# A change to a kernel

A Trainium2 kernel in raw Bass. Each change is traced through the code before it is run; then its result is given, and at the end why.

## The inputs

The reference program's inputs, by name, type and shape:

~~~text
L0_attn_hidden_states: float32 [1, 1024, 256]
L0_attn_ln1_w: float32 [256]
L0_attn_W_in: float32 [256, 770]
L0_attn_conv_w: float32 [4, 512]
L0_attn_conv_b: float32 [512]
L0_attn_dt_bias: float32 [2]
L0_attn_A_log: float32 [2]
L0_attn_D: float32 [2]
L0_attn_norm_w: float32 [256]
L0_attn_W_out: float32 [256, 256]
L0_attn_ln2_w: float32 [256]
L0_attn_w1: float32 [256, 1024]
L0_attn_w3: float32 [256, 1024]
L0_attn_w2: float32 [1024, 256]
L0_ffn_factors: float32 [8, 256, 256]
L0_ffn_bias: float32 [256]
L1_attn_W_Q: float32 [32, 256, 64]
L1_attn_W_K: float32 [8, 256, 64]
L1_attn_W_V: float32 [8, 256, 64]
L1_attn_W_O: float32 [8, 64, 256]
L1_ffn_gate_w: float32 [8, 256]
L1_ffn_w1: float32 [8, 704, 256]
L1_ffn_w3: float32 [8, 704, 256]
L1_ffn_w2: float32 [8, 256, 704]
~~~

## The kernel

This version passes the check below. Parts that the changes do not touch are left out, as marked.

~~~python
from contextlib import ExitStack
import numpy as np
import concourse.bass as bass
from concourse import mybir
F32 = mybir.dt.float32
BF16 = mybir.dt.bfloat16
I32 = mybir.dt.int32
U32 = mybir.dt.uint32
ALU = mybir.AluOpType
ACT = mybir.ActivationFunctionType
AX_X = mybir.AxisListType.X
P = 128
T = 1024
TT = T // P
D = 256
KD = D // P
GT = 4
GROUPS = TT // GT
GW = GT * P
EPS = 1e-5
# ... lines 21 to 27 left out
HEADS = 8
# ... lines 29 to 32 left out
E = 8
I = 704
IH = I // 2
IB = (I + P - 1) // P
# ... lines 37 to 51 stand in the diff
        def sem(name):
            return ctx.enter_context(nc.semaphore(name))
        def view(tensor, start, *dims):
            n = int(np.prod(dims))
            a = tensor[:, start:start + n]
            if len(dims) == 2:
                return a.rearrange("p (a b) -> p a b", a=dims[0])
            if len(dims) == 3:
                return a.rearrange("p (a b c) -> p a b c", a=dims[0], b=dims[1])
            return a
        early = sb("early", 2 * E * KD * I)
        mid = sb("mid", E * IB * D)
        at = 0
# ... lines 65 to 80 left out
        at = 0
# ... lines 82 to 91 left out
        state = view(mid, at, 2, H_SSD, P); at += 2 * H_SSD * P
        assert at <= E * IB * D
        qT = view(mid, 0, QB, T)
        kT = view(mid, QB * T, QB, T)
        v_sb = view(mid, 2 * QB * T, TT, QKV)
# ... lines 97 to 112 stand in the diff
        eaT = view(work, at, 2, IB, P); at += 2 * IB * P
        ey = view(work, at, 2, D); at += 2 * D
        assert at <= 7 * 1024
        cst = sb("cst", N_CONST)
        ident, le_m, gt_m, lt_m, ones = (cst[:, c:c + P] for c in (C_IDENT, C_LE, C_GT, C_LT, C_ONES))
        iota = cst[:, C_IOTA:C_IOTA + 24]
        small = sb("small", N_SMALL)
        bias_sb = sb("bias_sb", D)
        gate_t = sb("gate_sb", KD * E); gate_sb = view(gate_t, 0, KD, E)
        ident_b = sb("ident_b", P, BF16)
        neg_s = sb("neg_s", H_SSD * P, BF16)
        neg_a = sb("neg_a", P, BF16)
        stats_t = sb("stats", TT * 6); stats = view(stats_t, 0, TT, 6)
        mv_t = sb("mv", TT * 2); mv = view(mv_t, 0, TT, 2)
# ... lines 127 to 133 stand in the diff
        dec_t = sb("dec", 2 * TT * H_SSD)
        dec = view(dec_t, 0, 2, TT, H_SSD)
        nmax = sb("nmax", TT * HEADS)
# ... lines 137 to 150 stand in the diff
        s_small, s_const, s_win, s_mixw, s_ffnw = (sem(n) for n in (
            "small_loaded", "const_loaded", "win_loaded", "wout_loaded", "ffnw_loaded"))
# ... lines 153 to 159 stand in the diff
            "variance", "rstd", "normalised", "transposed", "feature_major"))
        s_var2, s_rstd2 = sem("variance2"), sem("rstd2")
        s_proj, s_evac, s_conv, s_xbc = (sem(n) for n in ("in_proj", "in_evac", "conv_tap", "conv_silu"))
        s_dtp, s_dtv, s_dta = sem("dt_proj"), sem("dt_vector"), sem("dt_scalar")
        s_decp, s_dec, s_dd = sem("decay_sum"), sem("decay_exp"), sem("decay_dt")
        s_ramp, s_front_tr, s_front_seg, s_front_g = (sem(n) for n in (
            "ramp", "chunk_transposed", "segments", "bc_product"))
        s_tok, s_exp, s_mt, s_ce, s_ddx = (sem(n) for n in ("chunk_tokens", "decays", "mt", "ce", "ddx"))
        s_y, s_st, s_state, s_yg, s_sq, s_ss = (sem(n) for n in (
            "y_sum", "state_sum", "state", "y_gated", "y_squared", "square_sum"))
        s_yv, s_yr = sem("y_variance"), sem("y_rstd")
        s_wn = sem("wout_scaled")
        s_mo, s_r2 = sem("mixer_out"), sem("mixer_residual")
        s_xr = sem("x_plus_residual")
        s_gu, s_sg, s_fa, s_fo, s_x1 = (sem(n) for n in (
            "ffn_gate_up", "ffn_silu", "ffn_act", "ffn_out", "x1"))
        s_fsum, s_wqsum = sem("factors_summed"), sem("wq_summed")
        s_xb, s_mx, s_x2 = sem("x_plus_bias"), sem("mixing"), sem("x2")
        s_qkv, s_qa, s_qd = sem("qkv"), sem("qkv_scalar"), sem("qkv_vector")
        s_sc, s_max, s_pr, s_pt, s_pT, s_pv = (sem(n) for n in (
# ... lines 180 to 194 stand in the diff
            g, j = divmod(q, 12)
            if j < 4:
                return qT[:, j, g * GW:(g + 1) * GW], float(DH) ** -0.5
            if j < 8:
# ... lines 199 to 201 left out
        PH_MIX, PH_FFN, PH_FAC, PH_ATT, PH_MOE = range(5)
        IN_FILLS = [(g, fb) for g in range(GROUPS) for fb in range(2, 6)] + [(g, fb) for g in range(GROUPS)
                                                                            for fb in range(2)]
        LAST = TILES_MAX - 1
        @block.sync
        def _(sp):
            xv = x_in.rearrange("(t p) d -> p t d", p=P)
            for g in range(GROUPS):
                sp.dma_start(x[:, g * GT:(g + 1) * GT, :], xv[:, g * GT:(g + 1) * GT, :]).then_inc(s_x[g], 16)
            sp.dma_start(win_sb, w_in.rearrange("(k p) n -> p k n", p=P)).then_inc(s_win, 16)
            sp.dma_start(wout_sb, w_out.rearrange("(k p) n -> p k n", p=P)).then_inc(s_mixw, 16)
            sp.dma_start(fac_sb, factors).then_inc(s_fac, 16)
            sp.dma_start(wq_sb, wq).then_inc(s_wq, 16)
            sp.dma_start(fw13, f_w13).then_inc(s_ffnw, 16)
# ... lines 216 to 224 stand in the diff
            sp.wait_ge(s_x1, TT)
            sp.dma_start(wo_sb, wo.rearrange("(c p) n -> p c n", p=P)).then_inc(s_wo, 16)
            sp.wait_ge(s_qa, GROUPS * 6)
            sp.wait_ge(s_qd, GROUPS * 6)
# ... lines 229 to 250 stand in the diff
            sp.wait_ge(s_out, TT * 16)
        @block.gpsimd
        def _(pool):
            n_pool = [0]
            def link(ins):
                n_pool[0] += 1
# ... lines 257 to 265 stand in the diff
                return a.unsqueeze(2).broadcast_to([P, H_SSD, P])
            def rstds(ph, g):
                pool.wait_ge(s_var, GROUPS * ph + g + 1)
                c = slice(g * GT, (g + 1) * GT)
                nc.gpsimd.tensor_tensor(rstd[:, c], veps[:, c], mhalf[:, c], ALU.pow).then_inc(s_rstd, 1)
                if ph == PH_MIX:
                    pool.wait_ge(s_var2, g + 1)
                    nc.gpsimd.tensor_tensor(rstd2[:, c], veps2[:, c], mhalf[:, c],
# ... lines 274 to 279 stand in the diff
            nc.gpsimd.tensor_scalar(fac_sb[:, 0], fac_sb[:, 0], float(1.0 / np.sqrt(RANK)), None,
                                    ALU.mult).then_inc(s_fsum, 1)
            for c in range(TT):
                b = c % 2
# ... lines 284 to 287 left out
                nc.gpsimd.tensor_tensor(by_head(ramp[:, b]), le_m.unsqueeze(1).broadcast_to([P, H_SSD, P]),
                                        along(dts[1][:, c, :]), ALU.mult).then_inc(s_ramp, 1)
# ... lines 290 to 295 left out
                if c < TT - 1:
                    nc.gpsimd.tensor_tensor(by_head(ddx[:, b]), tok[:, b, 0:P].unsqueeze(1).broadcast_to([P, H_SSD, P]),
                                            along(dts[2][:, c, :]), ALU.mult).then_inc(s_ddx, 1)
                if c > 0:
                    pool.wait_ge(s_exp, c + 1)
                    nc.gpsimd.tensor_tensor(by_head(ce[:, b]), cv[:, 2:4, c * P:(c + 1) * P],
                                            by_head(decays[:, b, 2 * P:]), ALU.mult).then_inc(s_ce, 1)
            pool.wait_ge(s_yv, 1)
            nc.gpsimd.tensor_tensor(rstd2[:, :], veps2[:, :], mhalf[:, :], ALU.pow).then_inc(s_yr, 1)
            for g in range(GROUPS):
                rstds(PH_FFN, g)
            for t in range(TT):
                pool.wait_ge(s_r2, t + 1)
                nc.gpsimd.tensor_tensor(x[:, t, :], x[:, t, :], xn[:, t, :], ALU.add).then_inc(s_xr, 1)
            pool.wait_ge(s_wq, 16)
            for r in range(1, QH):
                ins = nc.gpsimd.tensor_tensor(wq_sb[:, 0], wq_sb[:, 0], wq_sb[:, r], ALU.add)
                if r < QH - 1:
                    link(ins)
            ins.then_inc(s_wqsum, 1)
            pool.wait_ge(s_gate, 32)
            for g in range(GROUPS):
                rstds(PH_FAC, g)
# ... lines 319 to 343 stand in the diff
            def link(ins):
                n_act[0] += 1
                ins.then_inc(s_act, 1)
                act.wait_ge(s_act, n_act[0])
            def feature_major(ph, g, scale_col=None):
                act.wait_ge(s_tr, GROUPS * ph + g + 1)
                for k in range(KD):
                    dst = hT[:, k, g * GW:(g + 1) * GW]
                    if scale_col is None:
                        last = nc.scalar.copy(dst, ps[:, k, :])
                    else:
                        last = nc.scalar.activation(dst, ps[:, k, :], ACT.Copy,
                                                    scale=small[:, scale_col + k:scale_col + k + 1])
                last.then_inc(s_hT, 1)
            act.dma_start(cst[:, 0:P], const_in[:, 0:P]).then_inc(s_ident, 16)
            act.dma_start(small[:, :], small_in).then_inc(s_small, 16)
            act.dma_start(cst[:, P:], const_in[:, P:]).then_inc(s_const, 16)
# ... lines 361 to 364 left out
            def projected(q):
# ... lines 366 to 370 left out
                else:
                    c = fb - 2
                    nc.scalar.copy(xpad[:, c, TAPS - 1 + g * GW:TAPS - 1 + (g + 1) * GW], bank)
                    last = nc.scalar.activation(
                        cv[:, c, g * GW:(g + 1) * GW], bank, ACT.Identity,
                        scale=small[:, C_CONVW + 4 * c + 3:C_CONVW + 4 * c + 4],
                        bias=small[:, C_CONVB + c:C_CONVB + c + 1])
# ... lines 378 to 426 left out
            for q in range(0, GROUPS * 12, 2):
# ... lines 428 to 430 left out
                dst, scale = qkv_dst(q)
                nc.scalar.activation(dst, ps[:, 2 + q % 6, :], ACT.Copy, scale=scale).then_inc(s_qa, 1)
            def attend(u):
# ... lines 434 to 439 left out
                nc.scalar.activation(probs[u % 4][:, 0:w], src, ACT.Exp, bias=nmax[:, u:u + 1],
                                     accum_out=psums[:, u:u + 1]).then_inc(s_pr, 1)
            def probs_feature_major(u):
# ... lines 443 to 446 left out
                nc.scalar.copy(pT[u % 4][:, 0:w],
                               ps[:, 4:6, :].rearrange("p a b -> p (a b)")[:, 0:w]).then_inc(s_pT, 1)
            def z_feature_major(i):
                act.wait_ge(s_pv, (i + 1) * HEADS // 2)
# ... lines 451 to 467 stand in the diff
                nc.scalar.activation(eg, ps[:, 0:2, 0:IH], ACT.Silu).then_inc(s_esg, 1)
            def expert_aT(i, b):
                act.wait_ge(s_eat, i + 1)
                nc.scalar.copy(eaT[:, b, 0:4, :].rearrange("p a b -> p (a b)"), ps[:, 4, :]).then_inc(s_eaa, 1)
            def expert_y(i, b, first=False):
                act.wait_ge(s_ey, i + 1)
# ... lines 474 to 481 stand in the diff
                expert_aT(i, i)
                expert_silu(i + 1)
                expert_y(i, i, first=True)
            with act.Fori(1, LAST // 2) as j:
# ... lines 486 to 492 left out
        def _(dve):
            n_dve = [0]
            def link(ins):
                n_dve[0] += 1
                ins.then_inc(s_dve, 1)
                dve.wait_ge(s_dve, n_dve[0])
            V = nc.vector
            def variances(ph, src, g):
                for t in range(g * GT, (g + 1) * GT):
                    if ph == PH_FFN:
                        dve.wait_ge(s_r2, t + 1)
                    elif ph == PH_FAC:
# ... lines 505 to 512 stand in the diff
                    ins = V.bn_aggr(mv[:, t, :], stats[:, t, :])
                link(ins)
                c = slice(g * GT, (g + 1) * GT)
                if ph == PH_FFN:
                    link(V.tensor_tensor(veps2[:, c], mv[:, c, 0], mv[:, c, 0], ALU.mult))
                    V.scalar_tensor_tensor(veps[:, c], mv[:, c, 1], EPS, veps2[:, c], ALU.add,
                                           ALU.add).then_inc(s_var, 1)
                else:
                    V.tensor_scalar(veps[:, c], mv[:, c, 1], EPS, None, ALU.add).then_inc(s_var, 1)
            def normalise(ph, src, g):
                dve.wait_ge(s_rstd, GROUPS * ph + g + 1)
                for t in range(g * GT, (g + 1) * GT):
                    if ph > 0:
                        dve.wait_ge(s_tr, GROUPS * (ph - 1) + g + 1)
                    if ph == PH_FFN:
                        V.tensor_scalar(hh[:, t, :], src[:, t, :], rstd[:, t:t + 1], None,
                                        ALU.mult).then_inc(s_hh, 1)
                    else:
                        V.tensor_scalar(hh[:, t, :], src[:, t, :], mv[:, t, 0:1], rstd[:, t:t + 1],
                                        ALU.subtract, ALU.mult).then_inc(s_hh, 1)
# ... lines 533 to 535 left out
            for g in range(GROUPS):
                c = slice(g * GT, (g + 1) * GT)
                dve.wait_ge(s_rstd, g + 1)
                link(V.tensor_tensor(veps2[:, c], rstd[:, c], rstd[:, c], ALU.mult))
                link(V.tensor_tensor(veps2[:, c], veps2[:, c], mv[:, c, 1], ALU.mult))
                V.tensor_scalar(veps2[:, c], veps2[:, c], EPS, None, ALU.add).then_inc(s_var2, 1)
            for g in range(GROUPS):
# ... lines 543 to 545 left out
                for t in range(g * GT, (g + 1) * GT):
                    V.tensor_scalar(hh[:, t, :], x[:, t, :], mv[:, t, 0:1], rstd2[:, t:t + 1],
                                    ALU.subtract, ALU.mult).then_inc(s_hh, 1)
# ... lines 549 to 611 left out
            for c in range(TT):
# ... lines 613 to 625 left out
                for h in range(H_SSD):
                    ins = V.scalar_tensor_tensor(
# ... lines 628 to 671 left out
            for q in range(1, GROUPS * 12, 2):
                dve.wait_ge(s_qkv, q + 1)
                dst, scale = qkv_dst(q)
                V.tensor_scalar(dst, ps[:, 2 + q % 6, :], scale, None, ALU.mult).then_inc(s_qd, 1)
            def row_max(u):
# ... lines 677 to 679 left out
                V.tensor_reduce(nmax[:, u:u + 1], src, AX_X, ALU.max, negate=True).then_inc(s_max, 1)
            def normalised(u):
                w = (u // HEADS + 1) * P
                dve.wait_ge(s_pr, u + 1)
                V.reciprocal(pinv[:, u:u + 1], psums[:, u:u + 1]).then_inc(s_pinv, 1)
                dve.wait_ge(s_pinv, u + 1)
                V.tensor_scalar(probs[u % 4][:, 0:w], probs[u % 4][:, 0:w], pinv[:, u:u + 1], None,
                                ALU.mult).then_inc(s_pn, 1)
# ... lines 688 to 757 stand in the diff
                V.tensor_tensor(ea[:, b].rearrange("p (a c) -> p a c", a=2), eg, ps[:, 2:4, 0:IH],
                                ALU.mult).then_inc(s_ea, 1)
# ... lines 760 to 765 stand in the diff
                V.tensor_copy(eaT[0:ILAST, b, 5, :], ps[0:ILAST, 5, P:2 * P]).then_inc(s_ead, 1)
            expert_xT(0, 0)
            expert_xT(1, 1)
# ... lines 769 to 774 left out
            expert_xT(LAST, 0)
            expert_aT(LAST - 2, 0)
            expert_act(LAST - 1, 1)
            expert_aT(LAST - 1, 1)
# ... lines 779 to 788 stand in the diff
            mm = nc.tensor.matmul
            def transposes(ph, g):
                if ph or g:
                    pe.wait_ge(s_hT, GROUPS * ph + g)
                for t in range(g * GT, (g + 1) * GT):
                    pe.wait_ge(s_hh, TT * ph + t + 1)
                    for k in range(KD):
                        last = nc.tensor.transpose(ps[:, k, (t % GT) * P:(t % GT + 1) * P],
                                                   hh[:, t, k * P:(k + 1) * P], ident)
                last.then_inc(s_tr, 1)
# ... lines 799 to 801 left out
            pe.wait_ge(s_const, 16)
            pe.wait_ge(s_win, 16)
            for q, (g, fb) in enumerate(IN_FILLS):
                if q < 2 * CONV_BLOCKS and q % CONV_BLOCKS == 0:
                    pe.wait_ge(s_hT, g + 1)
# ... lines 807 to 821 left out
            mm(ps[:, 6, 16:32], ones, da, start=True, stop=True).then_inc(s_decp, 1)
# ... lines 823 to 844 left out
            def back(c):
# ... lines 846 to 941 left out
            pe.wait_ge(s_qa, GROUPS * 6)
            pe.wait_ge(s_qd, GROUPS * 6)
# ... lines 944 to 955 left out
            def probs_transposed(u):
# ... lines 957 to 960 left out
                for j in range(i + 1):
                    last = nc.tensor.transpose(ps[:, 4 + j // 4, (j % 4) * P:(j % 4 + 1) * P],
                                               probs[u % 4][:, j * P:(j + 1) * P], ident)
                last.then_inc(s_pt, 1)
            def attended(m):
# ... lines 966 to 972 stand in the diff
                        last = mm(ps[h * DH:(h + 1) * DH, 6 + i % 2, pair * P:(pair + 1) * P],
                                  v_sb[:, j, n * DH:(n + 1) * DH], pT[(2 * m + h) % 4][:, j * P:(j + 1) * P],
                                  start=(j == 0), stop=(j == i))
                last.then_inc(s_pv, 1)
            def attention_out(i):
                pe.wait_ge(s_zT, i + 1)
                for c in range(QB):
# ... lines 980 to 1008 stand in the diff
                    last = nc.tensor.transpose(ps[:, 7, k * P:(k + 1) * P], xs[:, b, k * P:(k + 1) * P], ident)
                last.then_inc(s_ext, 1)
            def expert_up(i, b):
                e = nc.tensor.value_load(eid[0:1, bass.ds(i, 1)], min_val=0, max_val=E - 1)
# ... lines 1013 to 1028 left out
            def expert_down(i, b, first=False):
# ... lines 1030 to 1032 left out
                if not first:
                    pe.wait_ge(s_eyc, i)
                we = ew2[:, bass.ds(e, 1), :].rearrange("p e (c n) -> p (e c) n", c=IB)
                for c in range(IB):
                    w = min(P, I - c * P)
# ... lines 1038 to 1044 stand in the diff
            expert_up(0, 0)
            pe.wait_ge(s_e2, (E + 1) * 16)
            def body(i, b, first=False):
                pe.wait_ge(s_exT, i + 2)
# ... lines 1049 to 1063 left out
def constants():
# ... lines 1065 to 1067 left out
    c[:, C_LE:C_LE + P] = r[:, None] <= r[None, :]
    c[:, C_GT:C_GT + P] = r[:, None] > r[None, :]
    c[:, C_LT:C_LT + P] = r[:, None] < r[None, :]
    c[:, C_ONES:C_ONES + P] = 1.0
# ... lines 1072 to 1077 stand in the diff
    from concourse.bass_utils import run_bass_kernel_spmd as run
    a = {k: np.asarray(v) for k, v in inputs.items()}
    def cols(v, n):
        return v.reshape(n, P).T
    def chunks(w):
        return w.reshape(w.shape[0] // P, P, w.shape[1]).transpose(1, 0, 2)
    small = np.concatenate(
# ... lines 1085 to 1088 left out
        axis=1)
# ... lines 1090 to 1121 left out
        args.append(nc.dram_tensor(name, v.shape, mybir.dt.from_np(v.dtype), kind="ExternalInput").ap())
# ... lines 1123 to 1126 left out
~~~

## The check

Each version is built for the chip and then run in the instruction-level simulator with its race detector on. The run must end, and the outputs must be finite and agree with the reference within bounds. A version can fail by a data race, a semaphore race, a deadlock, NaN or inf, wrong values, a read of memory that it has not written, or a refusal by the build. The simulator fills memory that was never written with NaN and refuses most reads of bytes that still belong to an earlier tile. The race detector takes semaphore waits and drains, with what follows from them, as order. Queue order serves between TensorE's matmuls and transposes, except in the row-tile case below; on another engine it does not order a compute instruction's write after an earlier compute instruction's read, whatever the distance. It also counts as data races, when nothing orders them, two engines on one PSUM bank and 32-partition quadrant, reads included; two matmuls from different row tiles of one tiling mode into one bank and quadrant; and two Pool instructions in which different Q7 cores both read or both write the same 16 partitions, the cores being counted from each operand's start partition. A wait on an engine's compute instruction covers its earlier compute instructions. Most reads of SBUF or PSUM bytes last written under another tensor's name are refused, padding included.

## Change 1, to the kernel above

~~~diff
--- before.py
+++ after.py
@@ -37,15 +37,18 @@
 ILAST = I - (IB - 1) * P
 TOP = 2
 TILES_MAX = TOP * T // P + E - 1
+SLOT_TILES = E * TT + 1
+SLOT_W = D + 2
 MASK = -1.0e30
 C_LN1, C_NORM, C_LN2, C_CONVW, C_CONVB, C_DTB, C_ALOG, C_D = 0, 2, 4, 6, 22, 26, 28, 30
 N_SMALL = 32
 C_IDENT, C_LE, C_GT, C_LT, C_ONES, C_NEGS, C_NEGA, C_IOTA = 0, 128, 256, 384, 512, 640, 768, 896
-N_CONST = C_IOTA + 24
+C_TOKEN = C_IOTA + 24
+N_CONST = C_TOKEN + TT + 1
 def build(nc, x_in, small_in, const_in, w_in, w_out, f_w13, f_w2, factors, ffn_bias, wq, wk, wv, wo,
           gate, m_w1, m_w3, m_w2, m_w2t, out):
-    slots_in = nc.dram_tensor("expert_in", [TILES_MAX * P, D], F32, kind="Internal").ap()
-    slots_out = nc.dram_tensor("expert_out", [TILES_MAX * P, D], F32, kind="Internal").ap()
+    slots_in = nc.dram_tensor("expert_in", [SLOT_TILES * P, SLOT_W], F32, kind="Internal").ap()
+    slots_out = nc.dram_tensor("expert_out", [TOP * T + P, D], F32, kind="Internal").ap()
     with ExitStack() as ctx:
         def sb(name, cols, dt=F32):
             return ctx.enter_context(nc.sbuf_tensor(name, [P, cols], dt))
@@ -97,16 +100,18 @@
         ew2 = view(mid, 0, E, IB * D)
         x_t = sb("x", TT * D); x = view(x_t, 0, TT, D)
         xn_t = sb("xn", TT * D); xn = view(xn_t, 0, TT, D)
-        hh_t = sb("hh", TT * D); hh = view(hh_t, 0, TT, D)
+        hh_t = sb("hh", TT * SLOT_W)
+        slot_rows = view(hh_t, 0, TT, SLOT_W); hh = slot_rows[:, :, 0:D]
         hT_t = sb("hT", KD * T); hT = view(hT_t, 0, KD, T)
         work = sb("work", 7 * 1024)
+        routed_T = view(hT_t, 1024, 2, KD * P)
         probs = [work[:, b * 1024:(b + 1) * 1024] for b in range(3)] + [hT_t[:, 0:1024]]
         pT = [work[:, 3072:4096], work[:, 4096:5120], xn_t[:, 0:1024], xn_t[:, 1024:2048]]
         zT = view(work, 5120, QB, P)
         wo_sb = view(work, 6144, QB, D)
         sgate = [view(work, 0, GW), view(work, GW, GW)]
         at = 0
-        xs = view(work, at, 2, D); at += 2 * D
+        xs = view(work, at, 2, SLOT_W); at += 2 * SLOT_W
         xsT = view(work, at, 2, KD, P); at += 2 * D
         eg = view(work, at, 2, IH); at += I
         ea = view(work, at, 2, I); at += 2 * I
@@ -127,7 +132,7 @@
         veps = sb("veps", TT); rstd = sb("rstd", TT)
         veps2 = sb("veps2", TT); rstd2 = sb("rstd2", TT)
         mhalf = sb("mhalf", TT)
-        zero = sb("zero", D)
+        pad = sb("pad", SLOT_W)
         dts_t = sb("dts", 10 * TT * H_SSD)
         dts = [view(dts_t, i * TT * H_SSD, TT, H_SSD) for i in range(10)]
         ea_log = sb("ea_log", H_SSD)
@@ -137,14 +142,23 @@
         psums = sb("psums", TT * HEADS)
         pinv = sb("pinv", TT * HEADS)
         rt_t = sb("rt", 8 * TT * E)
-        rt = [view(rt_t, i * TT * E, TT, E) for i in range(8)]
+        prob_e, top_v, chosen = (view(rt_t, i * TT * E, TT, E) for i in range(3))
+        onehot = view(rt_t, 3 * TT * E, TT, TOP, E)
+        slot_e = view(rt_t, 5 * TT * E, TT, TOP, E)
+        rank_e = view(rt_t, 7 * TT * E, TT, E)
+        base_e = view(dts_t, 0, TT + 1, E)
         rs_t = sb("rs", 12 * TT)
         rs = [rs_t[:, i * TT:(i + 1) * TT] for i in range(12)]
+        top_f = view(rs_t, 8 * TT, TT, TOP)
+        slot_f = view(rs_t, 10 * TT, TT, TOP)
         top_i_t = sb("top_i", TT * 8, U32); top_i = view(top_i_t, 0, TT, 8)
-        slot_i_t = sb("slot_i", TOP * TT, U32); slot_i = view(slot_i_t, 0, TOP, TT)
+        slot_i_t = sb("slot_i", TOP * TT, U32); slot_i = view(slot_i_t, 0, TT, TOP)
         ecmp = view(bias_sb, 0, 24, E)
-        eid_f = sb("eid_f", 24)
+        eid_f = bias_sb[:, 216:240]
         eid = sb("eid", 24, I32)
+        region = sb("region", 24, I32)
+        dest = top_i_t[:, 0:24]
+        dest_now = slot_i_t[:, 0:2]
         ps = ctx.enter_context(nc.psum_tensor("ps", [P, 8, 512], F32))
         s_x = [sem(f"x_loaded{g}") for g in range(GROUPS)]
         s_ident = sem("identity_loaded")
@@ -153,7 +167,7 @@
         s_fac, s_wq, s_kv, s_wo, s_gate = (sem(n) for n in (
             "factors_loaded", "wq_loaded", "kv_loaded", "wo_loaded", "gate_loaded"))
         s_e13, s_e2 = sem("expert_w13_loaded"), sem("expert_w2_loaded")
-        s_zeroed, s_zerodma = sem("zero_set"), sem("slots_cleared")
+        s_pad, s_padded = sem("pad_set"), sem("slots_padded")
         s_cbf = sem("bf16_constants")
         s_pool0 = sem("pool_constants")
         s_var, s_rstd, s_hh, s_tr, s_hT = (sem(n) for n in (
@@ -180,15 +194,17 @@
             "scores", "row_max", "exponentials", "probs_transposed", "pT", "attended"))
         s_pinv, s_pn = sem("sum_reciprocal"), sem("probs_normalised")
         s_zT, s_ao, s_x3 = sem("zT"), sem("attn_out"), sem("x3")
-        s_lg, s_rv, s_ra, s_cnt = sem("logits"), sem("router_vector"), sem("router_scalar"), sem("counts")
-        s_slots, s_scat = sem("slots"), sem("scattered")
+        s_rT, s_rTc, s_lg, s_lmax, s_lexp, s_chosen, s_cnt = (sem(n) for n in (
+            "routed_transposed", "routed_T", "logits", "logit_max", "logit_exp", "chosen", "counts"))
+        s_slots, s_scat, s_table, s_dest = sem("slots"), sem("scattered"), sem("tile_table"), sem("destinations")
+        s_dnow = sem("destinations_copied")
         s_xs = [sem(f"slot_tile_loaded{b}") for b in range(2)]
         s_ext, s_exT, s_eg, s_eu, s_esg, s_ea = (sem(n) for n in (
             "slot_tile_transposed", "slot_tile_T", "expert_gate", "expert_up", "expert_silu", "expert_act"))
         s_eat, s_eaa, s_ead, s_ey, s_eyc = (sem(n) for n in (
             "act_transposed", "act_T_scalar", "act_T_vector", "expert_y", "expert_y_copied"))
         s_eys = [sem(f"expert_y_stored{b}") for b in range(2)]
-        s_gath = sem("gathered")
+        s_back = [sem(f"expert_y_loaded{g}") for g in range(GROUPS)]
         s_fin, s_out = sem("final"), sem("stored")
         s_dve, s_act, s_pool = sem("vector_chain"), sem("scalar_chain"), sem("pool_chain")
         def qkv_dst(q):
@@ -216,9 +232,11 @@
             sp.dma_start(fw2, f_w2.rearrange("(f p) n -> p f n", p=P)).then_inc(s_ffnw, 16)
             sp.dma_start(bias_sb[:, :], ffn_bias).then_inc(s_gate, 16)
             sp.dma_start(gate_sb, gate).then_inc(s_gate, 16)
-            sp.wait_ge(s_zeroed, 1)
-            for i in range(TILES_MAX):
-                sp.dma_start(slots_in[i * P:(i + 1) * P, :], zero[:, :]).then_inc(s_zerodma, 16)
+            sp.wait_ge(s_pad, 1)
+            for e in range(E):
+                sp.dma_start(slots_in[e * T:(e + 1) * T, :].rearrange("(t p) w -> p t w", p=P),
+                             pad[:, :].unsqueeze(1).broadcast_to([P, TT, SLOT_W])).then_inc(s_padded, 16)
+            sp.dma_start(slots_in[E * T:, :], pad[:, :]).then_inc(s_padded, 16)
             sp.wait_ge(s_r2, TT)
             sp.dma_start(wk_sb, wk).then_inc(s_kv, 16)
             sp.dma_start(wv_sb, wv).then_inc(s_kv, 16)
@@ -229,22 +247,28 @@
             for e in range(E):
                 sp.dma_start(ew1[:, e], m_w1[:, e]).then_inc(s_e13, 16)
                 sp.dma_start(ew3[:, e], m_w3[:, e]).then_inc(s_e13, 16)
-            sp.wait_ge(s_x3, TT)
-            for e in range(E):
-                sp.dma_start(ew2[:, e, 0:(IB - 1) * D], m_w2[:, e]).then_inc(s_e2, 16)
-            sp.dma_start(mid[0:ILAST, :].rearrange("p (e r) -> p e r", e=E)[:, :, (IB - 1) * D:],
-                         m_w2t).then_inc(s_e2, 16)
             def load_slots(i, b):
-                sp.dma_start(xs[:, b], slots_in[bass.ts(i, P), :]).then_inc(s_xs[b], 16)
+                tile = nc.sync.value_load(region[0:1, bass.ds(i, 1)], min_val=0, max_val=SLOT_TILES - 1)
+                sp.dma_start(xs[:, b], slots_in[bass.ts(tile, P), :]).then_inc(s_xs[b], 16)
+            sp.wait_ge(s_table, 1)
             sp.wait_ge(s_scat, TOP * TT * 16)
             for b in range(2):
                 load_slots(b, b)
             with sp.Fori(0, LAST // 2 - 1) as j:
                 for b in range(2):
                     sp.wait_ge(s_ext, 2 * j + b + 1)
+                    sp.wait_ge(s_dest, 2 * j + b + 1)
                     load_slots(2 * j + b + 2, b)
             sp.wait_ge(s_ext, LAST - 1)
+            sp.wait_ge(s_dest, LAST - 1)
             load_slots(LAST, 0)
+            for b in range(2):
+                sp.wait_ge(s_eys[b], 16 * ((TILES_MAX + 1 - b) // 2))
+            back = slots_out[0:TOP * T, :].rearrange("(t p k) d -> p t k d", p=P, k=TOP)
+            for g in range(GROUPS):
+                c = slice(g * GT, (g + 1) * GT)
+                for k, dst in enumerate((xn, hh)):
+                    sp.dma_start(dst[:, c, :], back[:, c, k, :]).then_inc(s_back[g], 16)
             for t in range(TT):
                 sp.wait_ge(s_fin, t + 1)
                 sp.dma_start(out[t * P:(t + 1) * P, :], x[:, t, :]).then_inc(s_out, 16)
@@ -257,9 +281,10 @@
                 ins.then_inc(s_pool, 1)
                 pool.wait_ge(s_pool, n_pool[0])
             nc.gpsimd.memset(mhalf[:, :], -0.5).then_inc(s_pool0, 1)
-            nc.gpsimd.memset(zero[:, :], 0.0).then_inc(s_zeroed, 1)
             nc.gpsimd.memset(xpad[:, :, 0:TAPS - 1], 0.0).then_inc(s_pool0, 1)
             pool.wait_ge(s_pool0, 2)
+            nc.gpsimd.memset(pad[:, 0:D], 0.0)
+            nc.gpsimd.memset(pad[:, D + 1:], -1.0)
             def by_head(a):
                 return a.rearrange("p (h l) -> p h l", h=H_SSD)
             def along(a):
@@ -274,6 +299,8 @@
                                             ALU.pow).then_inc(s_rstd2, 1)
             for g in range(GROUPS):
                 rstds(PH_MIX, g)
+            pool.wait_ge(s_const, 16)
+            nc.gpsimd.tensor_copy(pad[:, D:D + 1], cst[:, C_TOKEN + TT:C_TOKEN + TT + 1]).then_inc(s_pad, 1)
             pool.wait_ge(s_fac, 16)
             for r in range(1, RANK):
                 link(nc.gpsimd.tensor_tensor(fac_sb[:, 0], fac_sb[:, 0], fac_sb[:, r], ALU.add))
@@ -319,25 +346,38 @@
                 for t in range(g * GT, (g + 1) * GT):
                     pool.wait_ge(s_hh, TT * PH_FAC + t + 1)
                     nc.gpsimd.tensor_tensor(x[:, t, :], x[:, t, :], bias_sb[:, :], ALU.add).then_inc(s_xb, 1)
-            for ph in (PH_ATT, PH_MOE):
-                for g in range(GROUPS):
-                    rstds(ph, g)
-            pool.wait_ge(s_zerodma, TILES_MAX * 16)
-            pool.wait_ge(s_slots, 1)
-            pool.wait_ge(s_hh, TT * PH_MOE + TT)
+            for g in range(GROUPS):
+                rstds(PH_ATT, g)
+            pool.wait_ge(s_padded, (E + 1) * 16)
             for t in range(TT):
+                pool.wait_ge(s_var, GROUPS * PH_MOE + t + 1)
+                nc.gpsimd.tensor_tensor(rstd[:, t:t + 1], veps[:, t:t + 1], mhalf[:, t:t + 1],
+                                        ALU.pow).then_inc(s_rstd, 1)
+                pool.wait_ge(s_slots, t + 1)
                 for k in range(TOP):
                     nc.gpsimd.indirect_dma_start(
-                        out=slots_in, out_offset=bass.IndirectOffsetOnAxis(ap=slot_i[:, k, t:t + 1], axis=0),
-                        in_=hh[:, t, :], in_offset=None).then_inc(s_scat, 16)
-            pool.wait_ge(s_scat, TOP * TT * 16)
-            for b in range(2):
-                pool.wait_ge(s_eys[b], 16 * ((TILES_MAX + 1 - b) // 2))
-            for t in range(TT):
-                for k, dst in enumerate((xn, hh)):
-                    nc.gpsimd.indirect_dma_start(
-                        out=dst[:, t, :], out_offset=None, in_=slots_out,
-                        in_offset=bass.IndirectOffsetOnAxis(ap=slot_i[:, k, t:t + 1], axis=0)).then_inc(s_gath, 16)
+                        out=slots_in, out_offset=bass.IndirectOffsetOnAxis(ap=slot_i[:, t, k:k + 1], axis=0),
+                        in_=slot_rows[:, t, :], in_offset=None).then_inc(s_scat, 16)
+            def return_rows(i, b, first=False):
+                pool.wait_ge(s_dest, i + 1)
+                if not (first and b == 0):
+                    pool.wait_ge(s_dnow, 2 * i)
+                if not first:
+                    pool.wait_ge(s_eys[b], 8 * (i - b))
+                nc.gpsimd.tensor_tensor(pad[:, 0:1], mhalf[:, 0:1], mhalf[:, 0:1], ALU.mult)
+                nc.gpsimd.tensor_copy(dest_now[:, b:b + 1], dest[:, bass.ds(i, 1)]).then_inc(s_dnow, 1)
+                pool.wait_ge(s_dnow, 2 * i + 1)
+                pool.wait_ge(s_eyc, i + 1)
+                nc.gpsimd.tensor_tensor(pad[:, 0:1], mhalf[:, 0:1], mhalf[:, 0:1], ALU.mult).then_inc(s_dnow, 1)
+                nc.gpsimd.indirect_dma_start(
+                    out=slots_out, out_offset=bass.IndirectOffsetOnAxis(ap=dest_now[:, b:b + 1], axis=0),
+                    in_=ey[:, b], in_offset=None).then_inc(s_eys[b], 16)
+            for i in range(2):
+                return_rows(i, i, first=True)
+            with pool.Fori(1, LAST // 2) as j:
+                for b in range(2):
+                    return_rows(2 * j + b, b)
+            return_rows(LAST, 0)
         @block.scalar
         def _(act):
             n_act = [0]
@@ -451,17 +491,32 @@
                 if i >= 1:
                     act.wait_ge(s_ao, i)
                 nc.scalar.copy(zT.rearrange("p a b -> p (a b)"), ps[:, 6 + i % 2, :]).then_inc(s_zT, 1)
-            for u in range(TT * HEADS + 5):
+            def routed_feature_major(i):
+                act.wait_ge(s_rT, i + 1)
+                if i >= 2:
+                    act.wait_ge(s_lg, i - 1)
+                nc.scalar.copy(routed_T[:, i % 2], ps[:, 6 + i % 2, 0:D]).then_inc(s_rTc, 1)
+            def logits_exp(i):
+                act.wait_ge(s_lmax, i + 1)
+                nc.scalar.activation(prob_e[:, i, :], ps[:, 6 + i % 2, D:D + E], ACT.Exp, bias=rs[0][:, i:i + 1],
+                                     accum_out=rs[1][:, i:i + 1]).then_inc(s_lexp, 1)
+            for u in range((TT + 1) * HEADS + 5):
+                if u >= 2 * HEADS and u % HEADS == 0:
+                    routed_feature_major(u // HEADS - 2)
+                if u >= 2 * HEADS and u % HEADS == 2:
+                    logits_exp(u // HEADS - 2)
                 if 3 <= u < TT * HEADS + 3:
                     probs_feature_major(u - 3)
                 if u < TT * HEADS:
                     attend(u)
-                if u >= HEADS and u % HEADS == 4:
+                if HEADS <= u < (TT + 1) * HEADS and u % HEADS == 4:
                     z_feature_major(u // HEADS - 1)
-            for g in range(GROUPS):
-                feature_major(PH_MOE, g)
-            act.wait_ge(s_rv, 1)
-            nc.scalar.activation(rt[1], rt[0], ACT.Exp).then_inc(s_ra, 1)
+                if u == (TT + 1) * HEADS - 1:
+                    act.wait_ge(s_x3, TT)
+                    for e in range(E):
+                        act.dma_start(ew2[:, e, 0:(IB - 1) * D], m_w2[:, e]).then_inc(s_e2, 16)
+                    act.dma_start(mid[0:ILAST, :].rearrange("p (e r) -> p e r", e=E)[:, :, (IB - 1) * D:],
+                                  m_w2t).then_inc(s_e2, 16)
             def expert_silu(i):
                 act.wait_ge(s_eg, i + 1)
                 act.wait_ge(s_ea, i)
@@ -474,8 +529,6 @@
                 if not first:
                     act.wait_ge(s_eys[b], 8 * (i - b))
                 nc.scalar.copy(ey[:, b], ps[:, 6, 0:D]).then_inc(s_eyc, 1)
-                act.wait_ge(s_eyc, i + 1)
-                act.dma_start(slots_out[bass.ts(i, P), :], ey[:, b]).then_inc(s_eys[b], 16)
             act.wait_ge(s_eg, 1)
             nc.scalar.activation(eg, ps[:, 0:2, 0:IH], ACT.Silu).then_inc(s_esg, 1)
             for i in range(2):
@@ -505,8 +558,6 @@
                         dve.wait_ge(s_x1, t + 1)
                     elif ph == PH_ATT:
                         dve.wait_ge(s_x2, t + 1)
-                    elif ph == PH_MOE:
-                        dve.wait_ge(s_x3, t + 1)
                     ins = V.bn_stats(stats[:, t, :], src[:, t, :])
                 link(ins)
                 for t in range(g * GT, (g + 1) * GT):
@@ -688,70 +739,80 @@
             def add_attention(i):
                 dve.wait_ge(s_ao, i + 1)
                 V.tensor_tensor(x[:, i, :], x[:, i, :], ps[:, 6 + i % 2, 0:D], ALU.add).then_inc(s_x3, 1)
-            for u in range(TT * HEADS + 7):
+            iota_e = iota[:, 0:E].unsqueeze(1).broadcast_to([P, TOP, E])
+            def route_variance(t):
+                dve.wait_ge(s_x3, t + 1)
+                link(V.bn_stats(stats[:, t, :], x[:, t, :]))
+                link(V.bn_aggr(mv[:, t, :], stats[:, t, :]))
+                V.tensor_scalar(veps[:, t:t + 1], mv[:, t, 1:2], EPS, None, ALU.add).then_inc(s_var, 1)
+            def route_normalise(t):
+                dve.wait_ge(s_rstd, GROUPS * PH_MOE + t + 1)
+                V.tensor_scalar(hh[:, t, :], x[:, t, :], mv[:, t, 0:1], rstd[:, t:t + 1],
+                                ALU.subtract, ALU.mult).then_inc(s_hh, 1)
+            def route_max(t):
+                dve.wait_ge(s_lg, t + 1)
+                V.tensor_reduce(rs[0][:, t:t + 1], ps[:, 6 + t % 2, D:D + E], AX_X, ALU.max,
+                                negate=True).then_inc(s_lmax, 1)
+            def route_choice(t):
+                dve.wait_ge(s_lexp, t + 1)
+                link(V.reciprocal(rs[2][:, t:t + 1], rs[1][:, t:t + 1]))
+                link(V.tensor_scalar(prob_e[:, t, :], prob_e[:, t, :], rs[2][:, t:t + 1], None, ALU.mult))
+                link(V.max(top_v[:, t, :], prob_e[:, t, :]))
+                link(V.max_index(top_i[:, t, :], top_v[:, t, :], prob_e[:, t, :]))
+                link(V.tensor_copy(top_f[:, t, :], top_i[:, t, 0:TOP]))
+                link(V.tensor_tensor(onehot[:, t], iota_e, top_f[:, t, :].unsqueeze(2).broadcast_to([P, TOP, E]),
+                                     ALU.is_equal))
+                V.tensor_tensor(chosen[:, t, :], onehot[:, t, 0, :], onehot[:, t, 1, :],
+                                ALU.add).then_inc(s_chosen, 1)
+                V.tensor_copy(slot_rows[:, t, D:D + 1], cst[:, C_TOKEN + t:C_TOKEN + t + 1])
+                V.tensor_copy(slot_rows[:, t, D + 1:], top_f[:, t, 0:1])
+            def route_slots(t):
+                dve.wait_ge(s_cnt, t + 1)
+                before = ps[:, 6 + t % 2, D + E:D + 2 * E]
+                totals = ps[:, 6 + t % 2, D + 2 * E:D + 3 * E]
+                V.tensor_tensor(rank_e[:, t, :], base_e[:, t, :], before, ALU.add)
+                link(V.tensor_tensor(base_e[:, t + 1, :], base_e[:, t, :], totals, ALU.add))
+                link(V.tensor_tensor(slot_e[:, t], onehot[:, t],
+                                     rank_e[:, t, :].unsqueeze(1).broadcast_to([P, TOP, E]), ALU.mult))
+                link(V.tensor_reduce(slot_f[:, t, :], slot_e[:, t], AX_X, ALU.add))
+                V.tensor_copy(slot_i[:, t, :], slot_f[:, t, :]).then_inc(s_slots, 1)
+            link(V.tensor_scalar(base_e[:, 0, :], iota[:, 0:E], float(T), None, ALU.mult))
+            for u in range((TT + 1) * HEADS + 5):
                 if u < TT * HEADS:
                     row_max(u)
                 if 1 <= u < TT * HEADS + 1:
                     normalised(u - 1)
-                if u >= HEADS and u % HEADS == 6:
+                if HEADS <= u < (TT + 1) * HEADS and u % HEADS == 5:
                     add_attention(u // HEADS - 1)
-            for g in range(GROUPS):
-                variances(PH_MOE, x, g)
-            for g in range(GROUPS):
-                normalise(PH_MOE, x, g)
-            dve.wait_ge(s_lg, 1)
-            logits = ps[:, 2, 0:TT * E].rearrange("p (t e) -> p t e", e=E)
-            def over_e(a):
-                return a.unsqueeze(2).broadcast_to([P, TT, E])
-            link(V.tensor_reduce(rs[0], logits, AX_X, ALU.max))
-            V.tensor_tensor(rt[0], logits, over_e(rs[0]), ALU.subtract).then_inc(s_rv, 1)
-            dve.wait_ge(s_ra, 1)
-            link(V.tensor_reduce(rs[1], rt[1], AX_X, ALU.add))
-            link(V.reciprocal(rs[2], rs[1]))
-            link(V.tensor_tensor(rt[1], rt[1], over_e(rs[2]), ALU.mult))
-            for t in range(TT):
-                ins = V.max(rt[2][:, t, :], rt[1][:, t, :])
-            link(ins)
-            for t in range(TT):
-                ins = V.max_index(top_i[:, t, :], rt[2][:, t, :], rt[1][:, t, :])
-            link(ins)
-            iota_e = iota[:, 0:E].unsqueeze(1).broadcast_to([P, TT, E])
+                    route_variance(u // HEADS - 1)
+                if HEADS <= u < (TT + 1) * HEADS and u % HEADS == 6:
+                    route_normalise(u // HEADS - 1)
+                if u >= 2 * HEADS and u % HEADS == 1:
+                    route_max(u // HEADS - 2)
+                if u >= 2 * HEADS and u % HEADS == 2:
+                    route_choice(u // HEADS - 2)
+                if u >= 2 * HEADS and u % HEADS == 4:
+                    route_slots(u // HEADS - 2)
+            link(V.tensor_scalar(rs[8], iota[:, 0:E], float(P), None, ALU.mult))
+            link(V.scalar_tensor_tensor(rs[9], iota[:, 0:E], -float(T), base_e[:, TT, :], ALU.mult, ALU.add))
+            link(V.tensor_tensor(prob_e, rs[9].unsqueeze(2).broadcast_to([P, E, TT]),
+                                 rs[8].unsqueeze(1).broadcast_to([P, E, TT]), ALU.is_gt))
+            link(V.tensor_reduce(rs[9], prob_e, AX_X, ALU.add))
+            link(V.tensor_tensor_scan(rs[8], cst[:, C_ONES:C_ONES + E], rs[9], 0.0, ALU.mult, ALU.add))
+            link(V.tensor_tensor(ecmp, iota.unsqueeze(2).broadcast_to([P, 24, E]),
+                                 rs[8].unsqueeze(1).broadcast_to([P, 24, E]), ALU.is_ge))
+            link(V.tensor_reduce(eid_f, ecmp, AX_X, ALU.add))
+            link(V.tensor_tensor(ecmp, ecmp, rs[9].unsqueeze(1).broadcast_to([P, 24, E]), ALU.mult))
+            first_tile = bias_sb[:, 192:216]
+            link(V.tensor_reduce(first_tile, ecmp, AX_X, ALU.add))
+            link(V.scalar_tensor_tensor(first_tile, eid_f, float(TT), first_tile, ALU.mult, ALU.subtract))
+            link(V.tensor_tensor(first_tile, first_tile, iota, ALU.add))
+            V.tensor_scalar(region[:, :], first_tile, float(SLOT_TILES - 1), None, ALU.min)
+            V.tensor_scalar(eid[:, :], eid_f, float(E - 1), None, ALU.min).then_inc(s_table, 1)
+            link(V.tensor_tensor(rs[3], top_v[:, :, 0], top_v[:, :, 1], ALU.add))
+            link(V.reciprocal(rs[4], rs[3]))
             for k in range(TOP):
-                V.tensor_copy(rs[3 + k], top_i[:, :, k])
-            link(V.tensor_tensor(rs[5], rt[2][:, :, 0], rt[2][:, :, 1], ALU.add))
-            for k in range(TOP):
-                ins = V.tensor_tensor(rt[3 + k], iota_e, over_e(rs[3 + k]), ALU.is_equal)
-            link(ins)
-            V.tensor_tensor(rt[5], rt[3], rt[4], ALU.add).then_inc(s_rv, 1)
-            link(V.reciprocal(rs[6], rs[5]))
-            for k in range(TOP):
-                V.tensor_tensor(rs[7 + k], rt[2][:, :, k], rs[6], ALU.mult)
-            dve.wait_ge(s_cnt, 1)
-            before = ps[:, 3, 0:TT * E].rearrange("p (t e) -> p t e", e=E)
-            totals = ps[:, 3, TT * E:2 * TT * E].rearrange("p (t e) -> p t e", e=E)
-            link(V.memset(rt[6][:, 0, :], 0.0))
-            for t in range(1, TT):
-                link(V.tensor_tensor(rt[6][:, t, :], rt[6][:, t - 1, :], totals[:, t - 1, :], ALU.add))
-            link(V.tensor_tensor(rs[9], rt[6][:, TT - 1, :], totals[:, TT - 1, :], ALU.add))
-            link(V.tensor_scalar(rs[10], iota[:, 0:E], float(P), None, ALU.mult))
-            link(V.tensor_tensor(rt[7], rs[9].unsqueeze(2).broadcast_to([P, E, TT]),
-                                 rs[10].unsqueeze(1).broadcast_to([P, E, TT]), ALU.is_gt))
-            link(V.tensor_reduce(rs[9], rt[7], AX_X, ALU.add))
-            link(V.tensor_tensor_scan(rs[10], cst[:, C_ONES:C_ONES + E], rs[9], 0.0, ALU.mult, ALU.add))
-            link(V.tensor_tensor(rs[9], rs[10], rs[9], ALU.subtract))
-            link(V.tensor_scalar(rs[9], rs[9], float(P), None, ALU.mult))
-            link(V.tensor_tensor(rt[6], rt[6], rs[9].unsqueeze(1).broadcast_to([P, TT, E]), ALU.add))
-            link(V.tensor_tensor(rt[6], rt[6], before, ALU.add))
-            for k in range(TOP):
-                link(V.tensor_tensor(rt[7], rt[3 + k], rt[6], ALU.mult))
-                link(V.tensor_reduce(rs[3 + k], rt[7], AX_X, ALU.add))
-            for k in range(TOP):
-                ins = V.tensor_copy(slot_i[:, k, :], rs[3 + k])
-            ins.then_inc(s_slots, 1)
-            link(V.tensor_tensor(ecmp, iota.unsqueeze(2).broadcast_to([P, 24, E]),
-                                 rs[10].unsqueeze(1).broadcast_to([P, 24, E]), ALU.is_ge))
-            link(V.tensor_reduce(eid_f[:, :], ecmp, AX_X, ALU.add))
-            V.tensor_scalar(eid[:, :], eid_f[:, :], float(E - 1), None, ALU.min).then_inc(s_slots, 1)
+                V.tensor_tensor(rs[5 + k], top_v[:, :, k], rs[4], ALU.mult)
             def expert_act(i, b):
                 dve.wait_ge(s_esg, i + 1)
                 dve.wait_ge(s_eu, i + 1)
@@ -760,6 +821,8 @@
             def expert_xT(i, b):
                 dve.wait_ge(s_ext, i + 1)
                 V.tensor_copy(xsT[:, b].rearrange("p a b -> p (a b)"), ps[:, 7, 0:D]).then_inc(s_exT, 1)
+                V.tensor_scalar(dest[:, bass.ds(i, 1)], xs[:, b, D + 1:], eid_f[:, bass.ds(i, 1)], xs[:, b, D:D + 1],
+                                ALU.not_equal, ALU.add).then_inc(s_dest, 1)
             def expert_aT(i, b):
                 dve.wait_ge(s_eat, i + 1)
                 V.tensor_copy(eaT[:, b, 4, :], ps[:, 5, 0:P])
@@ -779,10 +842,10 @@
             expert_act(LAST, 0)
             expert_aT(LAST, 0)
             for t in range(TT):
-                dve.wait_ge(s_gath, TOP * TT * 16)
-                link(V.scalar_tensor_tensor(x[:, t, :], xn[:, t, :], rs[7][:, t:t + 1], x[:, t, :],
+                dve.wait_ge(s_back[t // GT], TOP * 16)
+                link(V.scalar_tensor_tensor(x[:, t, :], xn[:, t, :], rs[5][:, t:t + 1], x[:, t, :],
                                             ALU.mult, ALU.add))
-                V.scalar_tensor_tensor(x[:, t, :], hh[:, t, :], rs[8][:, t:t + 1], x[:, t, :],
+                V.scalar_tensor_tensor(x[:, t, :], hh[:, t, :], rs[6][:, t:t + 1], x[:, t, :],
                                        ALU.mult, ALU.add).then_inc(s_fin, 1)
         @block.tensor
         def _(pe):
@@ -966,7 +1029,7 @@
                 i, pair = divmod(m, HEADS // 2)
                 pe.wait_ge(s_pT, 2 * m + 2)
                 if pair == 0 and i >= 2:
-                    pe.wait_ge(s_x3, i - 1)
+                    pe.wait_ge(s_slots, i - 1)
                 for j in range(i + 1):
                     for h in range(2):
                         n = 2 * pair + h
@@ -980,29 +1043,37 @@
                     last = mm(ps[:, 6 + i % 2, 0:D], zT[:, c, :], wo_sb[:, c, :], start=(c == 0), stop=(c == QB - 1))
                 last.then_inc(s_ao, 1)
             pe.wait_ge(s_wo, 16)
-            for u in range(TT * HEADS + 7):
+            def route_transposed(i):
+                pe.wait_ge(s_hh, TT * PH_MOE + i + 1)
+                for k in range(KD):
+                    last = nc.tensor.transpose(ps[:, 6 + i % 2, k * P:(k + 1) * P], hh[:, i, k * P:(k + 1) * P], ident)
+                last.then_inc(s_rT, 1)
+            def route_logits(i):
+                pe.wait_ge(s_rTc, i + 1)
+                for k in range(KD):
+                    last = mm(ps[:, 6 + i % 2, D:D + E], routed_T[:, i % 2, k * P:(k + 1) * P], gate_sb[:, k, :],
+                              start=(k == 0), stop=(k == KD - 1))
+                last.then_inc(s_lg, 1)
+            def route_counts(i):
+                pe.wait_ge(s_chosen, i + 1)
+                mm(ps[:, 6 + i % 2, D + E:D + 2 * E], lt_m, chosen[:, i, :], start=True, stop=True)
+                mm(ps[:, 6 + i % 2, D + 2 * E:D + 3 * E], ones, chosen[:, i, :], start=True, stop=True).then_inc(s_cnt, 1)
+            pe.wait_ge(s_gate, 32)
+            for u in range((TT + 1) * HEADS + 4):
                 if u < TT * HEADS:
                     scores(u)
                 if 3 <= u < TT * HEADS + 3:
                     probs_transposed(u - 3)
-                if u >= HEADS and u % HEADS == 6:
+                if HEADS <= u < (TT + 1) * HEADS and u % HEADS == 5:
                     attention_out(u // HEADS - 1)
+                if HEADS <= u < (TT + 1) * HEADS and u % HEADS == 7:
+                    route_transposed(u // HEADS - 1)
+                if u >= 2 * HEADS and u % HEADS == 0:
+                    route_logits(u // HEADS - 2)
+                if u >= 2 * HEADS and u % HEADS == 3:
+                    route_counts(u // HEADS - 2)
                 if 4 <= u < TT * HEADS + 4 and u % 2:
                     attended((u - 4) // 2)
-            for g in range(GROUPS):
-                transposes(PH_MOE, g)
-            pe.wait_ge(s_gate, 32)
-            for t in range(TT):
-                if t % GT == 0:
-                    pe.wait_ge(s_hT, GROUPS * PH_MOE + t // GT + 1)
-                for k in range(KD):
-                    last = mm(ps[:, 2, t * E:(t + 1) * E], hT[:, k, t * P:(t + 1) * P], gate_sb[:, k, :],
-                              start=(k == 0), stop=(k == KD - 1))
-            last.then_inc(s_lg, 1)
-            pe.wait_ge(s_rv, 2)
-            chosen = rt_t[:, 5 * TT * E:6 * TT * E]
-            mm(ps[:, 3, 0:TT * E], lt_m, chosen, start=True, stop=True)
-            mm(ps[:, 3, TT * E:2 * TT * E], ones, chosen, start=True, stop=True).then_inc(s_cnt, 1)
             def expert_x(i, b):
                 pe.wait_ge(s_xs[b], 8 * (i - b) + 16)
                 for k in range(KD):
@@ -1038,7 +1109,7 @@
                     last = mm(ps[:, 6, 0:D], eaT[0:w, b, c, :], we[0:w, c, :], start=(c == 0), stop=(c == IB - 1))
                 last.then_inc(s_ey, 1)
             pe.wait_ge(s_e13, 2 * E * 16)
-            pe.wait_ge(s_slots, 2)
+            pe.wait_ge(s_table, 1)
             expert_x(0, 0)
             pe.wait_ge(s_exT, 1)
             expert_x(1, 1)
@@ -1072,6 +1143,8 @@
     c[:, C_NEGS:C_NEGS + P] = np.where(r[None, :] < r[:, None], MASK, 0.0)
     c[:, C_NEGA:C_NEGA + P] = np.where(r[None, :] > r[:, None], MASK, 0.0)
     c[:, C_IOTA:C_IOTA + 24] = np.arange(24)[None, :]
+    c[:, C_TOKEN:C_TOKEN + TT] = TOP * (np.arange(TT)[None, :] * P + r[:, None])
+    c[:, C_TOKEN + TT] = TOP * T - 1 + r
     return c
 def kernel(**inputs):
     import concourse.bacc as bacc
~~~

### Trace

1. Hunks in order.
- Constants: `SLOT_TILES`=65, `SLOT_W`=258, nine more `cst` columns. `slots_in` is [8320, 258] and `slots_out` is [2176, 256].
- SBUF views: `slot_rows`/`hh` with pitch 258, `routed_T` in `hT_t` 1024:1536, `xs` 258 wide, `pad` for `zero`, new `rt`/`rs` views. `base_e` lies in `dts_t`, `eid_f` in `bias_sb`, `dest` in `top_i_t`, `dest_now` in `slot_i_t`.
- Semaphores: router, table, destination and return ones replace `s_rv`, `s_ra`, `s_gath` and the zeroing pair.
- Sync: pads the slots, loads tiles through `region`, returns rows with plain DMAs.
- Pool: fills `pad`, per-tile rstd and scatter, then `return_rows`.
- ACT: `routed_T` copy, logit exp, `ew2` loads; its store of `ey` goes.
- DVE: per-tile routing, tile table, `dest`, final sum on `s_back`.
- PE: routing inside the attention loop, banks 6 and 7.
- `constants()`: token numbers.

2. Index values. A real row carries 2*token and its first choice. `ALU.not_equal, ALU.add` gives 2*token for the first choice and 2*token+1 for the second. A pad row carries 2047+p and -1, so it gives 2048+p. The largest is 2175, and `slots_out` has `TOP * T + P` = 2176 rows, so every index is in bounds.

3. Tile table. Take expert counts that need 3 tiles for expert 0. The scan gives 3 first, so tile 3 has `eid_f`=1 and `first_tile`=3. `region` is 1*8-3+3=8, which is row 1024, expert 1's start. With 20 used tiles, tile 20 has `eid_f`=8 and 64-20+20=64. Tile 21 gives 65, cut to 64 by `float(SLOT_TILES - 1)`. Tile 64 is the all-pad tile. The columns `ecmp` 0:192, `first_tile` 192:216 and `eid_f` 216:240 are disjoint inside D=256.

4. Router counts. `base_e[:, 0]` starts at e*T; `before` from `lt_m` plus the running base gives unique slots below e*T+T. `rank_e` is covered by the next link's wait before `slot_e` reads it. Every DVE operation here has at most one PSUM input. Nine rows of `base_e` take 72 columns, inside the ten tables of `dts_t`; the old dt readers precede attention.

5. Bank 6+i%2, tile i=0. `attention_out` is PE u=13, `add_attention` DVE 13, `route_normalise` DVE 14, transposes PE 15, ACT copy 16, logits PE 16, max DVE 17, exp ACT 18, choice DVE 18, counts PE 19, slots DVE 20. From one engine's access to the bank to the next, the chain waits on the preceding engine's semaphore (`s_ao`, `s_hh`, `s_rT`, `s_rTc`, `s_lg`, `s_lmax`, `s_lexp`, `s_chosen`, `s_cnt`). `attended` for i=2 begins at m=8, u=21, with `s_slots >= 1`. No two engines meet in the bank, and `start=True` clears bits only when no group in its bank and quadrants is open. The Trainium skill's PSUM page requires exactly that separation by bank and quadrant.

6. Loop ends and deadlock. For i=7: output 69, transpose 71, logits 72, max 73, exp and choice 74, counts 75, slots 76. PE runs to 75, DVE and ACT to 76, so all occur. PE at u=21 waits for slots from DVE u=20, whose `row_max(20)` needs PE u=20, already issued. Pool's scatter(0) waits for DVE u=20, while DVE next needs rstd(1) at u=22. No cycle appears in the printed lines; the waits inside `scores` and `attend` are left out.

7. Phase counts. `s_var` and `s_rstd` stand at 8 after four two-group phases, then rise by one per tile: `GROUPS * PH_MOE + t + 1`. `s_hh` stands at 32 before tile 0. They agree.

8. Reuse of buffers. `routed_T[i % 2]` waits `s_lg >= i-1`. `dest_now` overwrites `slot_i` after `s_dest`, which follows `s_xs` and so Sync's `s_scat` wait of 256. `xs[b]` is reloaded only after both `s_ext` and `s_dest`. `work` use is 5188 columns, under 7168. `ew2` loads wait `s_x3 >= 8`, after which the queries, keys and values have no reader.

9. Are `pad` bytes defined and free? Two memsets and the copy precede `s_pad`, and Pool's later dummy writes follow `s_padded >= 144`, which is (E+1)*16. Settled.

10. `return_rows` by hand. i=0 adds 2 to `s_dnow` and starts a scatter on `s_eys[0]`. i=1 waits `s_dnow >= 2`, `s_eyc >= 2`, and starts one on `s_eys[1]`. i=2 waits `s_eys[0] >= 16`. The loop covers i=2 to 21, then 22. Sync's totals are 12*16 and 11*16. `ey[b]` is rewritten by ACT after the same `s_eys` wait. Each semaphore has one DMA in flight.

11. Do two scatters name the same DRAM row? Each padding row at partition p goes to 2048+p, whichever tile holds it. Within one tile the rows are unique. Across tiles they are not: if tiles 21 and 22 are both region 64, both write rows 2048 to 2175. Tile 22 uses b=0 and waits `s_eys[0] >= 176`, that is tile 20's scatter. Its `s_dnow` waits concern Pool instructions and `s_eyc >= 23` only the ACT copy. None waits for `s_eys[1]`, on which tile 21's scatter counts. The Trainium skill's DMA page says that DMAs sharing a queue are not ordered, only the completion semaphore orders them. So the writes are unordered.

12. How often? Total slots are 2048 over eight experts; unless the counts leave at most one spare tile of 23, two consecutive spare tiles collide. Neighbouring partly filled tiles can also share p in their pad tails. The bytes are zeros from zero rows, and Sync reads only `slots_out[0:TOP * T, :]`, so values do not suffer. Whether the detector follows the actual rows of an indirect write is not shown by the printed lines.

13. Final sum. `s_back[g]` reaches 32 from two DMAs, matching `TOP * 16`. `xn` and `hh` are free by then, as Sync already waited `s_scat` and `s_table`. The gates in `rs[5]` and `rs[6]` precede the expert waits that cover them.

14. Weighing. The routing arithmetic, banks, counts and buffer reuse close. The one open fault is DRAM rows 2048 and up, written by consecutive scatters on alternate semaphores with no order between them. A race report is the forecast, with real doubt because the colliding bytes are harmless and tracking of indirect rows is uncertain; otherwise the version would pass.

Verdict before the run: it fails with a data race (chance of passing: 46 in 100).

### Result

The version failed with a data race.

~~~text
RaceCondition: Single-core race (core 0)
WRITE(expert_out) without proper synchronization with prior op WRITE(expert_out) that updates expert_y_stored1 to 160, but this WRITE only waited on expert_y_stored1 >= 144. Both are SDMA packets (numbered per (queue, engine) ring, over the whole run, in the order their producers registered them): prior is packet #35 on SWDGE queue 0 (qPoolDynamic) engine 8; current is packet #36 on SWDGE queue 0 (qPoolDynamic) engine 8: same ring (engine 8), but no packet from #35 up to (not including) #36 carries DMB or WB, and a bit on the later packet itself orders nothing before it. Remedy: DMB or WB on t [cut]
Prior Instruction I-514 :  PL DMACopy out=[dt.float32@expert_out_set:[[256, 2176], [1, 256]]] in=[dt.float32@work_set+4932:[[7168, 128], [1, 256]], dt.uint32@slot_i_set+1:[[16, 128], [1, 1]], R[Pool_last_index_512]] queue=qPoolDynamic mode=Copy oob_is_err=True cce_op=AluOpType.bypass single_packet=False ant_dge_precooked=False  update:S[expert_y_stored1]+=16
Current Instruction I-493 :  PL DMACopy out=[dt.float32@expert_out_set:[[256, 2176], [1, 256]]] in=[dt.float32@work_set+4676:[[7168, 128], [1, 256]], dt.uint32@slot_i_set:[[16, 128], [1, 1]], R[Pool_last_index_491]] queue=qPoolDynamic mode=Copy oob_is_err=True cce_op=AluOpType.bypass single_packet=False ant_dge_precooked=False  update:S[expert_y_stored0]+=16
~~~

## Trying a fix

Step 11 found it. Prior I-514 is tile 19's scatter, raising `expert_y_stored1` to 160; current I-493 is tile 20's, and 144 is tile 19's own wait. Each scatter needs its predecessor's full count, `8 * (i + b)` on `s_eys[1 - b]`. The message's remedy is cut.

~~~diff
--- before.py
+++ after.py
@@ -369,4 +369,6 @@
                 pool.wait_ge(s_dnow, 2 * i + 1)
                 pool.wait_ge(s_eyc, i + 1)
+                if not (first and b == 0):
+                    pool.wait_ge(s_eys[1 - b], 8 * (i + b))
                 nc.gpsimd.tensor_tensor(pad[:, 0:1], mhalf[:, 0:1], mhalf[:, 0:1], ALU.mult).then_inc(s_dnow, 1)
                 nc.gpsimd.indirect_dma_start(
~~~

Tile 1 waits for 16 on `s_eys[0]`, tile 20 for 160 on `s_eys[1]`, tile 22 for 176: always the scatter just before, so shared padding rows are written in order through the chain. That scatter is already issued on the same engine, so no cycle arises, and no increment changes. The remaining risk is a fault in the last tiles, the return loads or the final sum, which the stop at tile 20 may have hidden. Chance of passing: 86 in 100.

The patched version passed the check.

In this run the check finds no race once tile i's scatter waits on the other semaphore for tile i-1; the patched version was not run on a chip. The patch cures the fault for the check. It gives up having two return scatters in flight, even where their rows are disjoint. The older `s_eys[b]` wait now repeats order that the previous call supplies; removing it was not tried.

## Why change 1 failed

One ring or queue does not order two DMAs' writes; the completion semaphore does. The rule is the DMA page's, and the message states it for one ring. Before the change, the alternating waits guarded stores to `slots_out[bass.ts(i, P), :]`, disjoint for each i, so no order between neighbours was needed. By the code a chip's results would not suffer: only `slots_out[0:TOP * T, :]` is read back, so the contested rows are never used (not run).

On a chip. Only the checker objects to this; by the code and the pages no harm to the result on a chip follows (not run).

The trace in hindsight. The verdict before the run was right. Step 11 decided it, on tiles 21 and 22; the run met the same mechanism two tiles earlier, on tiles 19 and 20. Step 12 left open whether the detector follows actual rows. The straight-line pair i=0 and i=1 had no such wait either, yet a loop pair was reported, so it likely does. Whether tiles 19 and 20 met through spare tiles or padded tails is not printed. Step 4's claim about the old dt readers, and step 6's absence of a cycle, rest partly on left-out lines. The patched version passed, so no second fault showed behind the first.

To carry over. When plain stores to disjoint rows become indirect scatters, check whether two scatters that can be in flight together can name one row, padding rows included, and, if so, whether the later one is ordered after the earlier one's completion semaphore rather than only after the one that shares its buffer.
